# A change to a kernel

A Trainium2 kernel in raw Bass. Each change is traced through the code before it is run; then its result is given, and at the end why.

## The inputs

From the reference program:

~~~python
kernel_name = 'mk_seq_postln_d1_jaxref_r8_a663a2'
~~~

The reference program's inputs, by name, type and shape:

~~~text
L0_attn_x: float32 [1, 2048, 256]
L0_attn_Wq: float32 [256, 256]
L0_attn_Wkv_down: float32 [256, 64]
L0_attn_Wk_up: float32 [64, 256]
L0_attn_Wv_up: float32 [64, 256]
L0_ffn_gate_w: float32 [16, 256]
L0_ffn_w1: float32 [16, 176, 256]
L0_ffn_w2: float32 [16, 256, 176]
L0_ffn_w3: float32 [16, 176, 256]
L0_ffn_sw1: float32 [352, 256]
L0_ffn_sw2: float32 [256, 352]
L0_ffn_sw3: float32 [352, 256]
~~~

## The kernel

This version passes the check below. Parts that the changes do not touch are left out, as marked.

~~~python
from contextlib import ExitStack
import numpy as np
import concourse.bass as bass
from concourse import mybir
F32 = mybir.dt.float32
F32R = mybir.dt.float32r
BF16 = mybir.dt.bfloat16
I32 = mybir.dt.int32
U32 = mybir.dt.uint32
ALU = mybir.AluOpType
ACT = mybir.ActivationFunctionType
AX = mybir.AxisListType
P = 128
HEADS, DH, LATENT = 16, 16, 64
# ... lines 15 to 18 left out
CH = 512
TPC = CH // P
GH = 4
UNITS_PER_CHUNK = HEADS // GH
SPLIT = 3 * DH
# ... lines 24 to 29 stand in the diff
    UNITS = NCH * UNITS_PER_CHUNK
    KT = E // P
    SCALE = 1.0 / float(np.sqrt(DH))
    steps = [(u, b) for u in range(UNITS) for b in range(TPC * (u // UNITS_PER_CHUNK + 1))]
    first_step = {}
    for s, (u, b) in enumerate(steps):
        first_step.setdefault(u, s)
    first_step[UNITS] = len(steps)
    def max_banks(u):
        c = u // UNITS_PER_CHUNK
# ... lines 40 to 73 stand in the diff
            return ctx.enter_context(nc.sbuf_tensor(name, shape, dt))
        def ps(name, shape):
            return ctx.enter_context(nc.psum_tensor(name, shape, F32))
        def sem(name):
            return ctx.enter_context(nc.semaphore(name))
# ... lines 79 to 85 stand in the diff
        x_split = sb("x_split", [P, 2, KT, CH], F32R)
# ... lines 87 to 92 stand in the diff
        kq_stage = sb("kq_stage", [P, 2, 2, CH], F32R)
        ident = sb("ident", [P, P])
        ident_b = sb("ident_b", [P, P], BF16)
        mask_b = sb("mask_b", [P, P], BF16)
        mx = sb("mx", [P, 2, GH * TPC, 4])
        mx_row = sb("mx_row", [P, 2, GH * TPC])
        m_rows = sb("m_rows", [GH * TPC, 2, 2, P], F32R)
        out_t = sb("out_t", [P, CH])
        recip = sb("recip", [P, TPC, GH])
        attn = sb("attn", [P, TPC, E])
        x_tok = sb("x_tok", [P, TPC, E])
        summed = sb("summed", [P, TPC, E])
        stats = sb("stats", [P, TPC, 6])
        mean_var = sb("mean_var", [P, TPC, 2])
# ... lines 107 to 122 stand in the diff
        kq_stored = sem("kq_stored")
        k_stacked = sem("k_stacked")
        q_stacked = sem("q_stacked")
        m_stacked = sem("m_stacked")
        consts_ready = sem("consts_ready")
        dve_consts = sem("dve_consts")
        zeros_low = sem("zeros_low")
        zeros_high = sem("zeros_high")
        ones_first = sem("ones_first")
        ones_ready = sem("ones_ready")
        w_ready = sem("w_ready")
        x_ready = sem("x_ready")
        pe_scores = sem("pe_scores")
        pe_max = sem("pe_max")
        pe_pv = sem("pe_pv")
        pe_aux = sem("pe_aux")
# ... lines 139 to 145 stand in the diff
        pv_done = sem("pv_done")
        dve_chain = sem("dve_chain")
        pool_chain = sem("pool_chain")
        var_ready = sem("var_ready")
        rstd_ready = sem("rstd_ready")
        x1_ready = sem("x1_ready")
# ... lines 152 to 170 stand in the diff
                m, j0 = g // 2, GH * (g % 2)
                if u == 0:
                    sp.wait_ge(zeros_low, 1)
                if u == 2:
                    sp.wait_ge(zeros_high, 1)
# ... lines 176 to 182 stand in the diff
                        src = kq_dram[c, 2 * m + 1, part].rearrange("(j two d) n -> two d j n", two=2, d=DH)
                        sp.dma_start(q_stack[r:r + DH, u % 4, par::2, :].bitcast(F32),
                                     src[par, :, j0 // 2:j0 // 2 + 2, :]).then_inc(q_stacked, 16)
            piece = 0
            for c in range(NCH):
                if c + 1 < NCH:
                    sp.wait_ge(x_ready, c + 1)
                    sp.dma_start(x_raw[:], t["xT"][:, (c + 1) * CH:(c + 2) * CH].rearrange("(k p) n -> p k n", p=P))\
                      .then_inc(x_loaded, 16)
                for n in range(4):
                    m, is_q = n // 2, n % 2
                    sp.wait_ge(kq_ready, 2 * (piece + 1))
                    sp.dma_start(kq_dram[c, n].rearrange("s p n -> p s n"), kq_stage[:, piece % 2].bitcast(F32)).then_inc(kq_stored, 16)
                    piece += 1
                    sp.wait_ge(kq_stored, 16 * piece)
                    if not is_q:
                        if piece > 1:
                            sp.wait_ge(k_stacked, 16 * 6 * (piece // 2))
                        for par in range(2):
                            for copy, part in enumerate((0, 0, 1)):
                                r = par * SPLIT + copy * DH
                                src = kq_dram[c, n, part].rearrange("(j two d) n -> two d j n", two=2, d=DH)
                                sp.dma_start(k_stack[r:r + DH, 4 * m:4 * m + 4, c * CH:(c + 1) * CH].bitcast(F32),
                                             src[par]).then_inc(k_stacked, 16)
                    elif c == 0:
# ... lines 208 to 214 stand in the diff
                        load_q(c * UNITS_PER_CHUNK + g)
            sp.wait_ge(x1_stored, 16 * NCH)
        @block.gpsimd
        def _(pool):
            chain = [0]
            def link(ins):
                chain[0] += 1
                ins.then_inc(pool_chain, 1)
                pool.wait_ge(pool_chain, chain[0])
            def split(hi, lo, src, done):
                link(nc.gpsimd.tensor_scalar(hi, src, 1.0, 0.0, ALU.mult, ALU.add))
# ... lines 226 to 242 stand in the diff
            nc.gpsimd.tensor_copy(ident_b[:], ident[:]).then_inc(consts_ready, 1)
            link(nc.gpsimd.memset(mask_b[:], 0.0))
            nc.gpsimd.affine_select(out=mask_b[:], in_=mask_b[:], compare_op=ALU.is_ge, fill=NEG, base=0,
                                    pattern=[[-1, P]], channel_multiplier=1).then_inc(consts_ready, 1)
            link(nc.gpsimd.memset(power[:], -0.5))
            def split_rope(c, n):
                k = 8 * c + n
                pool.wait_ge(roped_ready, k + 1)
                piece = k // 2
                if piece >= 2 and n % 2 == 0:
                    pool.wait_ge(kq_stored, 16 * (piece - 1))
                cols = slice(256 * (n % 2), 256 * (n % 2) + 256)
                split(kq_stage[:, piece % 2, 0, cols], kq_stage[:, piece % 2, 1, cols], roped[:, k % 2], kq_ready)
            def inverse_deviation(c):
                pool.wait_ge(var_ready, c + 1)
                nc.gpsimd.tensor_tensor(rstd[:], var_eps[:], power[:], ALU.pow).then_inc(rstd_ready, 1)
                pool.wait_ge(x1_ready, c + 1)
                pool.dma_start(x1_dram[c * CH:(c + 1) * CH, :].rearrange("(i p) n -> p i n", p=P), summed[:])\
# ... lines 261 to 276 stand in the diff
            def mask(s):
                u, b = steps[s]
                c = u // UNITS_PER_CHUNK
# ... lines 280 to 327 stand in the diff
                if kind == "latent":
                    pe.wait_ge(x_ready, c + 1)
                    if c == 0:
                        pe.wait_ge(w_ready, 1)
                    aux = aux_free(job)
                    k = 0
                    for kt in range(KT):
                        for a, b in ((0, 0), (0, 1), (1, 0)):
                            last = nc.tensor.matmul(aux, wd[:, a, kt, :], x_split[:, b, kt, :],
                                                    start=(k == 0), stop=(k == 3 * KT - 1))
                            k += 1
                    last.then_inc(pe_aux, 1)
                elif kind == "rope":
                    piece, half = n // 2, n % 2
# ... lines 342 to 348 stand in the diff
                        w0 = 256 * partner + P * m
                        if is_q:
                            k = 0
                            for kt in range(KT):
                                for a, b in ((0, 0), (0, 1), (1, 0)):
                                    last = nc.tensor.matmul(dst, wq[:, a, kt, w0:w0 + P], x_split[:, b, kt, cols],
# ... lines 355 to 360 left out
                    last.then_inc(pe_aux, 1)
                else:
                    aux = aux_free(job)
# ... lines 364 to 368 left out
                    last.then_inc(pe_aux, 1)
            def run_aux(job):
                if job[0] == "maxima":
                    pe.wait_ge(mx_ready, job[1] + 1)
                    aux = aux_free(job)
                    nc.tensor.transpose(aux[0:GH * TPC, 0:P], mx_row[:, job[1] % 2, :], ident[:]).then_inc(pe_aux, 1)
                elif job[0] == "out":
                    pe.wait_ge(pv_done, job[1] + 1)
                    aux = aux_free(job)
                    for i in range(TPC):
                        last = nc.tensor.transpose(aux[:, P * i:P * i + P], out_t[:, P * i:P * i + P], ident[:])
                    last.then_inc(pe_aux, 1)
                else:
                    projection(job)
            def max_bank(bank):
                u, h, i, kb = bank
                c = u // UNITS_PER_CHUNK
                n = max_no[bank]
                pair = (u % UNITS_PER_CHUNK) * 2 + h // 2
                if n > 2:
                    pe.wait_ge(max_done, n - 2)
                last = kb == c
                cols = (i + 1) * P if last else CH
                ins = nc.tensor.matmul(max_ps[:, n % 2, 0:cols], q_stack[0:STACK, u % 4, h, i * P:(i + 1) * P],
                                       k_stack[0:STACK, pair, kb * CH:kb * CH + cols], start=True, stop=not last)
                if last:
                    ins = nc.tensor.matmul(max_ps[:, n % 2, i * P:(i + 1) * P], ident_b[:], mask_b[:],
                                           start=False, stop=True)
                ins.then_inc(pe_max, 1)
            def max_unit(u):
# ... lines 399 to 423 stand in the diff
                off = max(0, P * (b - TPC * c))
# ... lines 425 to 431 stand in the diff
                    if u:
                        pe.wait_ge(pv_done, u)
# ... lines 434 to 473 stand in the diff
            def link(ins):
                chain[0] += 1
                ins.then_inc(dve_chain, 1)
# ... lines 477 to 484 stand in the diff
                n = max_no[bank]
                cols = (i + 1) * P if kb == c else CH
                if u >= 2 and (h, i, kb) == (0, 0, 0):
                    dve.wait_ge(mx_ready, u - 1)
                dve.wait_ge(pe_max, n)
                nc.vector.tensor_reduce(mx[:, u % 2, h * TPC + i, kb:kb + 1], max_ps[:, n % 2, 0:cols], AX.X, ALU.max)\
                  .then_inc(max_done, 1)
            def fold_maxima(u):
                c = u // UNITS_PER_CHUNK
                dve.wait_ge(max_done, max_no[max_banks(u)[-1]])
                if u >= 2:
# ... lines 496 to 535 stand in the diff
                    if u >= 2:
                        dve.wait_ge(m_stacked, 32 * (u - 1))
# ... lines 538 to 603 stand in the diff
HALF = INTER // 2
RANKS_AT = 8
RING = 4
def build_experts(nc, t, x1_dram, out):
    S, E = out.shape
    TT = S // P
    KT = E // P
# ... lines 611 to 615 left out
    with ExitStack() as ctx:
        def sb(name, shape, dt=F32):
            return ctx.enter_context(nc.sbuf_tensor(name, shape, dt))
        def ps(name, shape):
            return ctx.enter_context(nc.psum_tensor(name, shape, F32))
        def sem(name):
            return ctx.enter_context(nc.semaphore(name))
# ... lines 623 to 626 left out
        base = sb("base", [P, TT, E])
# ... lines 628 to 635 left out
        probs = sb("probs2", [P, TT, EXPERTS])
# ... lines 637 to 659 left out
        stats = sb("stats2", [P, TPC, 6])
        mean_var = sb("mean_var2", [P, TPC, 2])
# ... lines 662 to 720 left out
        def _(sp):
            sp.dma_start(x1[:], x1_dram.rearrange("(i p) n -> p i n", p=P)).then_inc(x1_loaded, 16)
            sp.dma_start(gate[:], t["gate"]).then_inc(small_loaded, 16)
            sp.dma_start(consts[:], t["consts"]).then_inc(small_loaded, 16)
            sp.dma_start(w_up[:, EXPERTS:], t["w_up"][:, EXPERTS:]).then_inc(shared_loaded, 16)
            sp.dma_start(w_dn[:, EXPERTS:], t["w_dn"][:, EXPERTS:]).then_inc(shared_loaded, 16)
            sp.wait_ge(zeros_ready, 1)
# ... lines 728 to 731 left out
            for e in range(0, EXPERTS, 4):
                sp.dma_start(w_up[:, e:e + 4], t["w_up"][:, e:e + 4]).then_inc(experts_loaded, 16)
                sp.dma_start(w_dn[:, e:e + 4], t["w_dn"][:, e:e + 4]).then_inc(experts_loaded, 16)
            sp.wait_ge(scattered, 16 * TOP_K * TT)
            def load(j, r, j0):
                if j0 >= RING:
                    sp.wait_ge(pe_xt, j + (1 - RING))
# ... lines 739 to 907 left out
        def _(dve):
            chain = [0]
            def link(ins):
                chain[0] += 1
                ins.then_inc(chain_sem, 1)
                dve.wait_ge(chain_sem, chain[0])
# ... lines 914 to 1009 left out
            for b in range(TT // TPC):
# ... lines 1011 to 1013 left out
                for i in range(TPC):
                    at = b * TPC + i
                    for k in range(TOP_K):
                        last = nc.vector.scalar_tensor_tensor(
# ... lines 1018 to 1047 left out
    cols = [h * DH + d for order in (own, partner) for h in range(HEADS) for d in order]
# ... lines 1049 to 1077 left out
def kernel(**inputs):
# ... lines 1079 to 1081 left out
    S, E = arrays["x"].shape
# ... lines 1083 to 1089 left out
~~~

## The check

Each version is built for the chip and then run in the instruction-level simulator with its race detector on. The run must end, and the outputs must be finite and agree with the reference within bounds. A version can fail by a data race, a semaphore race, a deadlock, NaN or inf, wrong values, a read of memory that it has not written, or a refusal by the build. The simulator fills memory that was never written with NaN and refuses most reads of bytes that still belong to an earlier tile. The race detector takes semaphore waits and drains, with what follows from them, as order. Queue order serves between TensorE's matmuls and transposes, except in the row-tile case below; on another engine it does not order a compute instruction's write after an earlier compute instruction's read, whatever the distance. It also counts as data races, when nothing orders them, two engines on one PSUM bank and 32-partition quadrant, reads included; two matmuls from different row tiles of one tiling mode into one bank and quadrant; and two Pool instructions in which different Q7 cores both read or both write the same 16 partitions, the cores being counted from each operand's start partition. A wait on an engine's compute instruction covers its earlier compute instructions. Most reads of SBUF or PSUM bytes last written under another tensor's name are refused, padding included.

## Change 1, to the kernel above

~~~diff
--- before.py
+++ after.py
@@ -24,6 +24,10 @@
 STACK = 2 * SPLIT
 ROWS = STACK + 2
 NEG = -3.0e38
+BANKS_A_STEP = 5
+MAX_AHEAD = 3
+JOBS_A_STEP = 2
+ROPE_AHEAD = 5
 def build_attention(nc, t, x1_dram):
     S, E = t["x"].shape
     NCH = S // CH
@@ -40,34 +44,49 @@
         return [(u, h, i, kb) for h in range(GH) for i in range(TPC) for kb in range(c + 1)]
     def projection_jobs(c):
         return [("latent", c, 0), ("rope", c, 0), ("rope", c, 1), ("rope", c, 2), ("rope", c, 3),
-                ("rope", c, 4), ("rope", c, 5), ("rope", c, 6), ("rope", c, 7), ("value", c, 0), ("value", c, 1)]
-    prologue = projection_jobs(0) + [("maxima", 0), ("maxima", 1)]
-    aux_at = {s: [] for s in range(len(steps) + 1)}
-    max_at = {s: [] for s in range(len(steps))}
-    for k, job in enumerate(projection_jobs(1)):
-        aux_at[k // 2].append(job)
+                ("value", c, 0), ("value", c, 1), ("rope", c, 4), ("rope", c, 5), ("rope", c, 6), ("rope", c, 7)]
+    NS = len(steps)
+    END = NS + 6
+    max_at = {s: [] for s in range(-1, END)}
+    aux_at = {s: [] for s in range(-1, END)}
+    at = NS
+    for u in reversed(range(UNITS)):
+        at = min(at, first_step[u] - MAX_AHEAD)
+        for bank in reversed(max_banks(u)):
+            while at >= 0 and len(max_at[at]) >= BANKS_A_STEP:
+                at -= 1
+            at = max(at, -1)
+            max_at[at].insert(0, bank)
+    last_bank_at = {u: max(s for s in max_at for m in max_at[s] if m[0] == u) for u in range(UNITS)}
+    first_bank_at = {u: min(s for s in max_at for m in max_at[s] if m[0] == u) for u in range(UNITS)}
+    at = NS
+    for c in reversed(range(NCH)):
+        for job in reversed(projection_jobs(c)):
+            if job[0] != "value":
+                at = min(at, first_bank_at[c * UNITS_PER_CHUNK + (2 if job[0] == "rope" and job[2] >= 4 else 0)] - ROPE_AHEAD)
+            at = min(at, first_step[c * UNITS_PER_CHUNK] - 2)
+            while at >= 0 and len(aux_at[at]) >= JOBS_A_STEP:
+                at -= 1
+            at = max(at, -1)
+            aux_at[at].insert(0, job)
     for u in range(UNITS):
-        s0, n = first_step[u], first_step[u + 1] - first_step[u]
-        if u + 2 < UNITS:
-            banks = max_banks(u + 2)
-            for k in range(n):
-                max_at[s0 + k] = banks[k * len(banks) // n:(k + 1) * len(banks) // n]
-        if 2 <= u + 1 < UNITS:
-            aux_at[s0].append(("maxima", u + 1))
-        if u >= 1:
-            aux_at[s0 + 2].append(("out", u - 1))
-    aux_at[len(steps)].append(("out", UNITS - 1))
-    for c in range(2, NCH):
-        s0 = first_step[(c - 1) * UNITS_PER_CHUNK]
-        for k, job in enumerate(projection_jobs(c)):
-            aux_at[s0 + 1 + k].append(job)
-    aux_order = prologue + [j for s in range(len(steps) + 1) for j in aux_at[s]]
+        after = last_bank_at[u] + 1 if last_bank_at[u] >= 0 else -1
+        aux_at[after].insert(0, ("maxima", u)) if after >= 0 else aux_at[after].append(("maxima", u))
+        aux_at[first_step[u + 1] + 2].append(("out", u))
+    for u in range(4, UNITS):
+        assert first_bank_at[u] > first_step[u - 3], u
+    norm_at = {first_step[(c + 1) * UNITS_PER_CHUNK] + 3: c for c in range(NCH)}
+    aux_order = [j for s in range(-1, END) for j in aux_at[s]]
     aux_no = {j: n + 1 for n, j in enumerate(aux_order)}
-    max_order = max_banks(0) + max_banks(1) + [m for s in range(len(steps)) for m in max_at[s]]
+    by_act = {j: n + 1 for n, j in enumerate(j for j in aux_order if j[0] in ("rope", "value"))}
+    by_dve = {j: n + 1 for n, j in enumerate(j for j in aux_order if j[0] not in ("rope", "value"))}
+    max_order = [m for s in range(-1, END) for m in max_at[s]]
     max_no = {m: n + 1 for n, m in enumerate(max_order)}
     diag_before = [0]
     for u, b in steps:
-        diag_before.append(diag_before[-1] + 2 * (b >= TPC * (u // UNITS_PER_CHUNK)))
+        diag_before.append(diag_before[-1] + (b >= TPC * (u // UNITS_PER_CHUNK)))
+    def quarters(items, n=4):
+        return [items[len(items) * k // n:len(items) * (k + 1) // n] for k in range(n)]
     kq_dram = nc.dram_tensor("kq_split", (NCH, 4, 2, P, CH), F32, kind="Internal").ap()
     with ExitStack() as ctx:
         def sb(name, shape, dt=F32):
@@ -79,7 +98,7 @@
         k_stack = sb("k_stack", [ROWS, HEADS // 2, S], F32R)
         q_stack = sb("q_stack", [ROWS, 4, GH, CH], F32R)
         v_ones = sb("v_ones", [P, S // P, HEADS, DH + 1])
-        probs = sb("probs", [P, 4, 2, CH])
+        probs = sb("probs", [P, 2, GH, CH])
         w_raw = sb("w_raw", [P, 2048])
         w_split = sb("w_split", [P, 2, 2048], F32R)
         x_raw = sb("x_raw", [P, KT, CH])
@@ -87,6 +106,7 @@
         rope = sb("rope_sb", [P, 2, CH])
         latent = sb("latent", [P, CH], F32R)
         latent_hi = sb("latent_hi", [P, CH], F32R)
+        rope_raw = sb("rope_raw", [P, 2, CH])
         by_cos = sb("by_cos", [P, 256])
         by_sin = sb("by_sin", [P, 256])
         roped = sb("roped", [P, 2, 256])
@@ -107,16 +127,17 @@
         power = sb("power", [P, TPC])
         var_eps = sb("var_eps", [P, TPC])
         rstd = sb("rstd", [P, TPC])
-        scores = ps("scores", [P, 2, 2, CH])
+        scores = ps("scores", [P, 3, CH])
         max_ps = ps("max_ps", [P, 2, CH])
         pv_ps = ps("pv_ps", [P, CH])
-        aux_ps = ps("aux_ps", [P, CH])
+        aux_ps = ps("aux_ps", [P, 2, CH])
         OFF_Q, OFF_D, OFF_K, OFF_V = 0, 1024, 1280, 1792
         wq = w_split[:, :, OFF_Q:OFF_D].rearrange("p s (k n) -> p s k n", k=KT)
         wd = w_split[:, :, OFF_D:OFF_K].rearrange("p s (k n) -> p s k n", k=KT)
         wk = w_split[:, :, OFF_K:OFF_V]
         wv = w_split[:, :, OFF_V:2048]
-        w_loaded = sem("w_loaded")
+        w_loaded = [sem(f"w_loaded{n}") for n in range(3)]
+        hi_ready = sem("hi_ready")
         x_loaded = sem("x_loaded")
         rope_loaded = sem("rope_loaded")
         tok_loaded = sem("tok_loaded")
@@ -139,7 +160,8 @@
         exp_done = sem("exp_done")
         mask_done = sem("mask_done")
         max_done = sem("max_done")
-        aux_done = sem("aux_done")
+        act_read = sem("act_read")
+        dve_read = sem("dve_read")
         roped_ready = sem("roped_ready")
         kq_ready = sem("kq_ready")
         mx_ready = sem("mx_ready")
@@ -152,19 +174,21 @@
         x1_stored = sem("x1_stored")
         block = ctx.enter_context(nc.Block())
         def aux_bank(job):
-            n = aux_no[job]
-            return scores[:, 1, 1] if n <= len(prologue) and n % 2 == 0 else aux_ps[:]
-        def rope_after(c):
-            return 8 * (c + 1)
+            return aux_ps[:, aux_no[job] % 2]
+        def wait_read(eng, job):
+            if job in by_act:
+                eng.wait_ge(act_read, by_act[job])
+            else:
+                eng.wait_ge(dve_read, by_dve[job])
         @block.sync
         def _(sp):
             sp.dma_start(x_raw[:], t["xT"][:, 0:CH].rearrange("(k p) n -> p k n", p=P)).then_inc(x_loaded, 16)
             sp.dma_start(w_raw[:, OFF_D:OFF_K].rearrange("p (k n) -> p k n", k=KT),
-                         t["w_down"].rearrange("(k p) n -> p k n", p=P)).then_inc(w_loaded, 16)
+                         t["w_down"].rearrange("(k p) n -> p k n", p=P)).then_inc(w_loaded[0], 16)
+            sp.dma_start(w_raw[:, OFF_K:OFF_V], t["w_k"]).then_inc(w_loaded[1], 16)
+            sp.dma_start(w_raw[:, OFF_V:2048], t["w_v"]).then_inc(w_loaded[1], 16)
             sp.dma_start(w_raw[:, OFF_Q:OFF_D].rearrange("p (k n) -> p k n", k=KT),
-                         t["w_q"].rearrange("(k p) n -> p k n", p=P)).then_inc(w_loaded, 16)
-            sp.dma_start(w_raw[:, OFF_K:OFF_V], t["w_k"]).then_inc(w_loaded, 16)
-            sp.dma_start(w_raw[:, OFF_V:2048], t["w_v"]).then_inc(w_loaded, 16)
+                         t["w_q"].rearrange("(k p) n -> p k n", p=P)).then_inc(w_loaded[2], 16)
             sp.dma_start(rope[:], t["rope"][:, :, 0:CH]).then_inc(rope_loaded, 16)
             def load_q(u):
                 c, g = divmod(u, UNITS_PER_CHUNK)
@@ -176,7 +200,7 @@
                 if u:
                     sp.wait_ge(q_stacked, 16 * 6 * u)
                 if u >= 4:
-                    sp.wait_ge(pe_scores, 2 * first_step[u - 3])
+                    sp.wait_ge(pe_scores, GH * first_step[u - 3])
                 for par in range(2):
                     for copy, part in enumerate((0, 1, 0)):
                         r = par * SPLIT + copy * DH
@@ -208,7 +232,7 @@
                         load_q(2 * m)
                         load_q(2 * m + 1)
                 if c + 1 < NCH:
-                    sp.wait_ge(roped_ready, rope_after(c))
+                    sp.wait_ge(roped_ready, 8 * (c + 1))
                     sp.dma_start(rope[:], t["rope"][:, :, (c + 1) * CH:(c + 2) * CH]).then_inc(rope_loaded, 16)
                 if c > 0:
                     for g in range(UNITS_PER_CHUNK):
@@ -226,17 +250,15 @@
                 nc.gpsimd.tensor_tensor(lo, src, hi.bitcast(F32), ALU.subtract).then_inc(done, 1)
             def split_x(c):
                 pool.wait_ge(x_loaded, 16 * (c + 1))
-                if c:
-                    pool.wait_ge(pe_aux, aux_no[("rope", c - 1, 7)])
+                pool.wait_ge(pe_aux, aux_no[("rope", c - 1, 7)])
                 split(x_split[:, 0], x_split[:, 1], x_raw[:], x_ready)
+                pool.wait_ge(x_ready, c + 1)
             def load_tokens(c):
                 pool.dma_start(x_tok[:], t["x"][c * CH:(c + 1) * CH, :].rearrange("(i p) n -> p i n", p=P))\
                     .then_inc(tok_loaded, 16)
             load_tokens(0)
-            split_x(0)
-            pool.wait_ge(w_loaded, 64)
-            split(w_split[:, 0], w_split[:, 1], w_raw[:], w_ready)
-            nc.gpsimd.memset(q_stack[0:STACK, 2:4].bitcast(F32), 0.0).then_inc(zeros_high, 1)
+            nc.gpsimd.memset(q_stack[0:STACK, 0:2].bitcast(F32), 0.0).then_inc(zeros_low, 1)
+            link(nc.gpsimd.memset(k_stack[STACK:ROWS, :, 0:CH].bitcast(F32), 1.0))
             link(nc.gpsimd.memset(ident[:], 0.0))
             link(nc.gpsimd.affine_select(out=ident[:], in_=ident[:], compare_op=ALU.not_equal, fill=1.0, base=0,
                                          pattern=[[-1, P]], channel_multiplier=1))
@@ -261,16 +283,15 @@
                     .then_inc(x1_stored, 16)
                 if c + 1 < NCH:
                     load_tokens(c + 1)
-            def own_part(jobs):
+            def split_jobs(jobs):
                 for job in jobs:
-                    if job[0] == "out" and job[1] % UNITS_PER_CHUNK == UNITS_PER_CHUNK - 1:
-                        inverse_deviation(job[1] // UNITS_PER_CHUNK)
                     if job[0] == "rope":
                         split_rope(job[1], job[2])
-                    if job[0] == "value" and job[2] == 1 and job[1] + 1 < NCH:
+                    if job[0] == "rope" and job[2] == 3 and job[1] == 0:
+                        nc.gpsimd.memset(q_stack[0:STACK, 2:4].bitcast(F32), 0.0).then_inc(zeros_high, 1)
+                    if job[0] == "rope" and job[2] == 7 and job[1] + 1 < NCH:
                         c = job[1] + 1
                         split_x(c)
-                        pool.wait_ge(x_ready, c + 1)
                         nc.gpsimd.memset(k_stack[STACK:ROWS, :, c * CH:(c + 1) * CH].bitcast(F32), 1.0)\
                             .then_inc(ones_ready, 1)
                         pool.wait_ge(ones_ready, c)
@@ -280,48 +301,79 @@
                 if b < TPC * c:
                     return
                 off = P * (b - TPC * c)
-                for half in range(2):
-                    pool.wait_ge(exp_done, 2 * s + half + 1)
-                    v = probs[:, (2 * s + half) % 4, :, off:off + P]
-                    nc.gpsimd.affine_select(out=v, in_=v, compare_op=ALU.is_ge, fill=0.0, base=0,
-                                            pattern=[[0, 2], [1, P]], channel_multiplier=-1).then_inc(mask_done, 1)
-            own_part(prologue)
-            for s in range(len(steps)):
-                mask(s)
-                own_part(aux_at[s])
-            own_part(aux_at[len(steps)])
+                pool.wait_ge(exp_done, GH * (s + 1))
+                v = probs[:, s % 2, :, off:off + P]
+                nc.gpsimd.affine_select(out=v, in_=v, compare_op=ALU.is_ge, fill=0.0, base=0,
+                                        pattern=[[0, GH], [1, P]], channel_multiplier=-1).then_inc(mask_done, 1)
+            split_jobs(aux_at[-1])
+            for s in range(END):
+                if s < NS:
+                    mask(s)
+                if s:
+                    split_jobs(aux_at[s - 1])
+                if s in norm_at:
+                    inverse_deviation(norm_at[s])
         @block.scalar
         def _(act):
+            act.wait_ge(x_loaded, 16)
+            nc.scalar.activation(x_split[:, 0], x_raw[:], ACT.Copy).then_inc(hi_ready, 1)
+            for n, (lo, hi, full) in enumerate(((OFF_D, OFF_K, 16), (OFF_K, 2048, 32), (OFF_Q, OFF_D, 16))):
+                act.wait_ge(w_loaded[n], full)
+                nc.scalar.activation(w_split[:, 0, lo:hi], w_raw[:, lo:hi], ACT.Copy).then_inc(hi_ready, 1)
             def store_maxima(u):
-                act.wait_ge(aux_done, aux_no[("maxima", u)])
+                wait_read(act, ("maxima", u))
                 if u:
                     act.wait_ge(m_stacked, 32 * u)
                 for part in range(2):
                     act.dma_start(q_stack[STACK + part:STACK + part + 1, u % 4].rearrange("o h n -> o (h n)").bitcast(F32),
                                   m_rows[:, u % 2, part, :].bitcast(F32)).then_inc(m_stacked, 16)
-            store_maxima(0)
-            store_maxima(1)
-            for s, (u, b) in enumerate(steps):
-                c = u // UNITS_PER_CHUNK
-                off = max(0, P * (b - TPC * c))
-                for half in range(2):
-                    n = 2 * s + half
-                    act.wait_ge(pe_scores, n + 1)
-                    if s >= 2:
-                        act.wait_ge(pe_pv, s - 1)
-                    nc.scalar.activation(probs[:, n % 4, :, off:CH], scores[:, n % 2, :, off:CH], ACT.Exp)\
-                      .then_inc(exp_done, 1)
-                for job in aux_at[s]:
-                    if job[0] == "maxima":
+            def read_aux(job):
+                kind, c, n = job
+                act.wait_ge(pe_aux, aux_no[job])
+                if kind == "rope":
+                    k = 8 * c + n
+                    if k >= 2:
+                        act.wait_ge(roped_ready, k - 1)
+                    nc.scalar.activation(rope_raw[:, k % 2], aux_bank(job), ACT.Copy).then_inc(act_read, 1)
+                else:
+                    nc.scalar.activation(v_ones[:, TPC * c + 2 * n:TPC * c + 2 * n + 2, :, 0:DH],
+                                         aux_bank(job).rearrange("p (t h d) -> p t h d", t=2, h=HEADS), ACT.Copy)\
+                      .then_inc(act_read, 1)
+            def run_jobs(jobs):
+                for job in jobs:
+                    if job in by_act:
+                        read_aux(job)
+                    elif job[0] == "maxima":
                         store_maxima(job[1])
+            def copy_output(u):
+                act.wait_ge(pe_pv, first_step[u + 1])
+                if u:
+                    act.wait_ge(pe_aux, aux_no[("out", u - 1)])
+                nc.scalar.activation(out_t[:], pv_ps[:], ACT.Copy).then_inc(pv_done, 1)
+            run_jobs(aux_at[-1])
+            for s in range(END):
+                jobs = quarters(aux_at[s], 2)
+                if s < NS:
+                    u, b = steps[s]
+                    off = max(0, P * (b - TPC * (u // UNITS_PER_CHUNK)))
+                for h in range(GH):
+                    if s < NS:
+                        n = GH * s + h
+                        act.wait_ge(pe_scores, n + 1)
+                        if s >= 2:
+                            act.wait_ge(pe_pv, s - 1)
+                        nc.scalar.activation(probs[:, s % 2, h, off:CH], scores[:, n % 3, off:CH], ACT.Exp)\
+                          .then_inc(exp_done, 1)
+                    if h % 2:
+                        run_jobs(jobs[h // 2])
+                if s == NS or (s and s < NS and steps[s][1] == 0):
+                    copy_output(steps[s - 1][0])
         @block.tensor
         def _(pe):
             def aux_free(job):
                 n = aux_no[job]
-                if n > len(prologue):
-                    pe.wait_ge(aux_done, n - 1)
-                elif n > 2:
-                    pe.wait_ge(aux_done, n - 2)
+                if n > 2:
+                    wait_read(pe, aux_order[n - 3])
                 return aux_bank(job)
             def projection(job):
                 kind, c, n = job
@@ -342,7 +394,9 @@
                     m, is_q = piece // 2, piece % 2
                     cols = slice(256 * half, 256 * half + 256)
                     if n == 0:
-                        pe.wait_ge(aux_done, aux_no[("latent", c, 0)])
+                        wait_read(pe, ("latent", c, 0))
+                    if c == 0 and n < 3:
+                        pe.wait_ge(w_ready, 3 if n == 2 else 2)
                     aux = aux_free(job)
                     for partner in range(2):
                         dst = aux[:, 256 * partner:256 * partner + 256]
@@ -399,25 +453,19 @@
                 c, g = divmod(u, UNITS_PER_CHUNK)
                 pe.wait_ge(k_stacked, 16 * 6 * (2 * c + g // 2 + 1))
                 pe.wait_ge(q_stacked, 16 * 6 * (u + 1))
-            def score_half(s, half):
+            def score_head(s, h):
                 u, b = steps[s]
                 c, g = divmod(u, UNITS_PER_CHUNK)
                 off = max(0, P * (b - TPC * c))
-                n = 2 * s + half
-                if n == 0:
-                    pe.wait_ge(aux_done, len(prologue))
-                if n >= 2:
-                    pe.wait_ge(exp_done, n - 1)
-                if b == 0 and half == 0:
+                n = GH * s + h
+                if n >= 3:
+                    pe.wait_ge(exp_done, n - 2)
+                if b == 0 and h == 0:
                     pe.wait_ge(m_stacked, 32 * (u + 1))
-                    pe.wait_ge(ones_first, 1)
                     if c:
                         pe.wait_ge(ones_ready, c)
-                for k in range(2):
-                    h = 2 * half + k
-                    last = nc.tensor.matmul(scores[:, n % 2, k, off:CH], k_stack[:, 2 * g + half, b * P:(b + 1) * P],
-                                            q_stack[:, u % 4, h, off:CH], start=True, stop=True)
-                last.then_inc(pe_scores, 1)
+                nc.tensor.matmul(scores[:, n % 3, off:CH], k_stack[:, 2 * g + h // 2, b * P:(b + 1) * P],
+                                 q_stack[:, u % 4, h, off:CH], start=True, stop=True).then_inc(pe_scores, 1)
             def values(s, part):
                 u, b = steps[s]
                 c, g = divmod(u, UNITS_PER_CHUNK)
@@ -425,7 +473,7 @@
                 lo, hi = max(off, 256 * part), 256 * part + 256
                 if lo >= hi:
                     return
-                pe.wait_ge(exp_done, 2 * s + 2)
+                pe.wait_ge(exp_done, GH * (s + 1))
                 if b >= TPC * c:
                     pe.wait_ge(mask_done, diag_before[s + 1])
                 if b == 0:
@@ -434,40 +482,38 @@
                     else:
                         pe.wait_ge(dve_consts, 2)
                     if g == 0:
-                        pe.wait_ge(aux_done, aux_no[("value", c, 1)])
+                        wait_read(pe, ("value", c, 1))
                 for h in range(GH):
                     last = nc.tensor.matmul(pv_ps[32 * h:32 * h + DH + 1, lo:hi], v_ones[:, b, GH * g + h, :],
-                                            probs[:, (2 * s + h // 2) % 4, h % 2, lo:hi],
+                                            probs[:, s % 2, h, lo:hi],
                                             start=(b == 0 and part == 0), stop=(b == TPC * (c + 1) - 1),
                                             skip_group_check=True)
                 if part:
                     last.then_inc(pe_pv, 1)
-            for job in prologue:
-                if job[0] == "maxima":
-                    pe.wait_ge(consts_ready, 2)
-                    max_unit(job[1])
-                    for bank in max_banks(job[1]):
-                        max_bank(bank)
-                run_aux(job)
-            for s, (u, b) in enumerate(steps):
-                if b == 0 and u + 2 < UNITS:
-                    max_unit(u + 2)
-                banks, jobs = max_at[s], aux_at[s]
-                n, quarter = len(banks), [len(banks) * k // 4 for k in range(5)]
+            def run_banks(banks):
+                for bank in banks:
+                    if bank[1:] == (0, 0, 0):
+                        max_unit(bank[0])
+                    max_bank(bank)
+            def before_scores():
+                for job in aux_at[-1]:
+                    if job[0] == "maxima":
+                        pe.wait_ge(consts_ready, 2)
+                        run_banks(m for m in max_at[-1] if m[0] == job[1])
+                    run_aux(job)
+                run_banks(m for m in max_at[-1] if last_bank_at[m[0]] >= 0)
+            before_scores()
+            for s in range(END):
+                banks, jobs = quarters(max_at[s]), quarters(aux_at[s], 2)
                 for k in range(4):
-                    for bank in banks[quarter[k]:quarter[k + 1]]:
-                        max_bank(bank)
-                    if k in (0, 2):
-                        score_half(s, k // 2)
-                    else:
-                        if s:
+                    run_banks(banks[k])
+                    if s < NS:
+                        score_head(s, k)
+                    if k % 2:
+                        if 1 <= s <= NS:
                             values(s - 1, k // 2)
-                        for job in (jobs[:(len(jobs) + 1) // 2] if k == 1 else jobs[(len(jobs) + 1) // 2:]):
+                        for job in jobs[k // 2]:
                             run_aux(job)
-            for part in range(2):
-                values(len(steps) - 1, part)
-            for job in aux_at[len(steps)]:
-                run_aux(job)
         @block.vector
         def _(dve):
             chain = [0]
@@ -477,8 +523,12 @@
                 dve.wait_ge(dve_chain, chain[0])
             nc.vector.memset(pv_ps[:], 0.0).then_inc(dve_consts, 1)
             nc.vector.memset(v_ones[:, :, :, DH:DH + 1], 1.0).then_inc(dve_consts, 1)
-            nc.vector.memset(q_stack[0:STACK, 0:2].bitcast(F32), 0.0).then_inc(zeros_low, 1)
-            nc.vector.memset(k_stack[STACK:ROWS, :, 0:CH].bitcast(F32), 1.0).then_inc(ones_first, 1)
+            dve.wait_ge(hi_ready, 1)
+            nc.vector.tensor_tensor(x_split[:, 1], x_raw[:], x_split[:, 0].bitcast(F32), ALU.subtract).then_inc(x_ready, 1)
+            for n, (lo, hi) in enumerate(((OFF_D, OFF_K), (OFF_K, 2048), (OFF_Q, OFF_D))):
+                dve.wait_ge(hi_ready, n + 2)
+                nc.vector.tensor_tensor(w_split[:, 1, lo:hi], w_raw[:, lo:hi], w_split[:, 0, lo:hi].bitcast(F32),
+                                        ALU.subtract).then_inc(w_ready, 1)
             def reduce_bank(bank):
                 u, h, i, kb = bank
                 c = u // UNITS_PER_CHUNK
@@ -496,40 +546,18 @@
                     dve.wait_ge(pe_aux, aux_no[("maxima", u - 2)])
                 nc.vector.tensor_reduce(mx_row[:, u % 2, :], mx[:, u % 2, :, 0:c + 1], AX.X, ALU.max)\
                   .then_inc(mx_ready, 1)
-            def run_aux(job):
+            def read_aux(job):
                 dve.wait_ge(pe_aux, aux_no[job])
                 kind = job[0]
                 aux = aux_bank(job)
                 if kind == "latent":
                     if job[1]:
-                        dve.wait_ge(pe_aux, aux_no[("value", job[1] - 1, 1)])
-                        dve.wait_ge(aux_done, aux_no[("latent", job[1] - 1, 0)])
+                        dve.wait_ge(pe_aux, aux_no[("rope", job[1] - 1, 5)])
+                        dve.wait_ge(dve_read, by_dve[("latent", job[1] - 1, 0)])
                     link(nc.vector.tensor_copy(latent_hi[LATENT:P], aux[LATENT:P]))
                     link(nc.vector.tensor_copy(latent[0:LATENT], aux[0:LATENT]))
                     nc.vector.tensor_tensor(latent[LATENT:P], aux[LATENT:P], latent_hi[LATENT:P].bitcast(F32),
-                                            ALU.subtract).then_inc(aux_done, 1)
-                elif kind == "rope":
-                    c, n = job[1:]
-                    k = 8 * c + n
-                    scale = SCALE if (n // 2) % 2 else 1.0
-                    cols = slice(256 * (n % 2), 256 * (n % 2) + 256)
-                    if n == 0:
-                        dve.wait_ge(rope_loaded, 16 * (c + 1))
-                    if k:
-                        dve.wait_ge(roped_ready, k)
-                    nc.vector.scalar_tensor_tensor(out=by_cos[:], in0=aux[:, 0:256], scalar=scale,
-                                                   in1=rope[:, 0, cols], op0=ALU.mult, op1=ALU.mult)
-                    nc.vector.scalar_tensor_tensor(out=by_sin[:], in0=aux[:, 256:512], scalar=scale,
-                                                   in1=rope[:, 1, cols], op0=ALU.mult, op1=ALU.mult)\
-                      .then_inc(aux_done, 1)
-                    dve.wait_ge(aux_done, aux_no[job])
-                    if k >= 2:
-                        dve.wait_ge(kq_ready, k - 1)
-                    nc.vector.tensor_tensor(roped[:, k % 2], by_cos[:], by_sin[:], ALU.add).then_inc(roped_ready, 1)
-                elif kind == "value":
-                    c, n = job[1:]
-                    nc.vector.tensor_copy(v_ones[:, TPC * c + 2 * n:TPC * c + 2 * n + 2, :, 0:DH],
-                                          aux.rearrange("p (t h d) -> p t h d", t=2, h=HEADS)).then_inc(aux_done, 1)
+                                            ALU.subtract).then_inc(dve_read, 1)
                 elif kind == "maxima":
                     u = job[1]
                     src = aux[0:GH * TPC, 0:P]
@@ -538,66 +566,90 @@
                     link(nc.vector.tensor_scalar(m_rows[:, u % 2, 0, :], src, -1.0, None, ALU.mult))
                     nc.vector.scalar_tensor_tensor(out=m_rows[:, u % 2, 1, :], in0=src, scalar=-1.0,
                                                    in1=m_rows[:, u % 2, 0, :].bitcast(F32), op0=ALU.mult,
-                                                   op1=ALU.subtract).then_inc(aux_done, 1)
+                                                   op1=ALU.subtract).then_inc(dve_read, 1)
                 else:
-                    normalise(job[1])
-            def copy_output(u):
-                dve.wait_ge(pe_pv, first_step[u + 1])
+                    normalise(job)
+            def rotate(job):
+                c, n = job[1:]
+                k = 8 * c + n
+                scale = SCALE if (n // 2) % 2 else 1.0
+                cols = slice(256 * (n % 2), 256 * (n % 2) + 256)
+                if n == 0:
+                    dve.wait_ge(rope_loaded, 16 * (c + 1))
+                dve.wait_ge(act_read, by_act[job])
+                if k:
+                    dve.wait_ge(roped_ready, k)
+                nc.vector.scalar_tensor_tensor(out=by_cos[:], in0=rope_raw[:, k % 2, 0:256], scalar=scale,
+                                               in1=rope[:, 0, cols], op0=ALU.mult, op1=ALU.mult)
+                link(nc.vector.scalar_tensor_tensor(out=by_sin[:], in0=rope_raw[:, k % 2, 256:512], scalar=scale,
+                                                    in1=rope[:, 1, cols], op0=ALU.mult, op1=ALU.mult))
+                if k >= 2:
+                    dve.wait_ge(kq_ready, k - 1)
+                nc.vector.tensor_tensor(roped[:, k % 2], by_cos[:], by_sin[:], ALU.add).then_inc(roped_ready, 1)
+            def normalise(job):
+                u = job[1]
+                c, g = divmod(u, UNITS_PER_CHUNK)
+                v = aux_bank(job).rearrange("p (i h d) -> p i h d", i=TPC, h=GH)
                 if u:
-                    dve.wait_ge(pe_aux, aux_no[("out", u - 1)])
-                nc.vector.tensor_copy(out_t[:], pv_ps[:]).then_inc(pv_done, 1)
-            def normalise(u):
-                c, g = divmod(u, UNITS_PER_CHUNK)
-                v = aux_ps[:].rearrange("p (i h d) -> p i h d", i=TPC, h=GH)
-                if u:
-                    dve.wait_ge(aux_done, aux_no[("out", u - 1)])
+                    dve.wait_ge(dve_read, by_dve[("out", u - 1)])
                 link(nc.vector.reciprocal(recip[:], v[:, :, :, DH]))
-                if g == 0 and c:
-                    dve.wait_ge(x1_ready, c)
                 a = attn[:, :, g * GH * DH:(g + 1) * GH * DH].rearrange("p i (h d) -> p i h d", h=GH)
                 nc.vector.tensor_tensor(a, v[:, :, :, 0:DH],
                                         recip[:].unsqueeze(3).to_broadcast([P, TPC, GH, DH]), ALU.mult)\
-                  .then_inc(aux_done, 1)
-                if g == UNITS_PER_CHUNK - 1:
-                    layer_norm(c, aux_no[("out", u)])
-            def layer_norm(c, turn):
-                dve.wait_ge(aux_done, turn)
+                  .then_inc(dve_read, 1)
+            def variance(c):
+                dve.wait_ge(dve_read, by_dve[("out", c * UNITS_PER_CHUNK + UNITS_PER_CHUNK - 1)])
                 dve.wait_ge(tok_loaded, 16 * (c + 1))
                 if c:
                     dve.wait_ge(x1_stored, 16 * c)
+                    dve.wait_ge(x1_ready, c)
                 link(nc.vector.tensor_tensor(summed[:], attn[:], x_tok[:], ALU.add))
                 for i in range(TPC):
-                    link(nc.vector.bn_stats(stats[:, i, :], summed[:, i, :]))
+                    last = nc.vector.bn_stats(stats[:, i, :], summed[:, i, :])
+                link(last)
                 for i in range(TPC):
-                    link(nc.vector.bn_aggr(mean_var[:, i, :], stats[:, i, :]))
+                    last = nc.vector.bn_aggr(mean_var[:, i, :], stats[:, i, :])
+                link(last)
                 nc.vector.tensor_scalar(var_eps[:], mean_var[:, :, 1], EPS, None, ALU.add).then_inc(var_ready, 1)
+            def layer_norm(c):
                 dve.wait_ge(rstd_ready, c + 1)
                 for i in range(TPC):
                     last = nc.vector.tensor_scalar(summed[:, i, :], summed[:, i, :], mean_var[:, i, 0:1],
                                                    rstd[:, i:i + 1], ALU.subtract, ALU.mult)
                 last.then_inc(x1_ready, 1)
-            for job in prologue:
+            for job in aux_at[-1]:
                 if job[0] == "maxima":
-                    for bank in max_banks(job[1]):
+                    for bank in max_at[-1]:
+                        if bank[0] == job[1]:
+                            reduce_bank(bank)
+                    fold_maxima(job[1])
+                if job in by_dve:
+                    read_aux(job)
+                elif job[0] == "rope":
+                    rotate(job)
+            for bank in max_at[-1]:
+                if last_bank_at[bank[0]] >= 0:
+                    reduce_bank(bank)
+            for s in range(END):
+                banks, jobs = quarters(max_at[s]), quarters(aux_at[s], 2)
+                for k in range(4):
+                    for bank in banks[k]:
                         reduce_bank(bank)
-                    fold_maxima(job[1])
-                run_aux(job)
-            for s, (u, b) in enumerate(steps):
-                banks, jobs = max_at[s], aux_at[s]
-                quarter = [len(banks) * k // 4 for k in range(5)]
-                for k in range(4):
-                    for bank in banks[quarter[k]:quarter[k + 1]]:
-                        reduce_bank(bank)
+                    if k == 0 and s:
+                        for job in aux_at[s - 1]:
+                            if job[0] == "rope":
+                                rotate(job)
                     if k % 2:
-                        for job in (jobs[:(len(jobs) + 1) // 2] if k == 1 else jobs[(len(jobs) + 1) // 2:]):
-                            run_aux(job)
-                if s + 1 == first_step[u + 1] and u + 2 < UNITS:
-                    fold_maxima(u + 2)
-                if b == 0 and u:
-                    copy_output(u - 1)
-            copy_output(UNITS - 1)
-            for job in aux_at[len(steps)]:
-                run_aux(job)
+                        for job in jobs[k // 2]:
+                            if job in by_dve:
+                                read_aux(job)
+                for u in range(UNITS):
+                    if last_bank_at[u] == s:
+                        fold_maxima(u)
+                if s in norm_at:
+                    variance(norm_at[s])
+                if s - 1 in norm_at:
+                    layer_norm(norm_at[s - 1])
 INTER = 176
 EXPERTS = 16
 TOP_K = 2
~~~

### Trace

1. Hunks in order.
   - Constants 5, 3, 2 and 5 are added.
   - New back-to-front schedules fill `max_at` and `aux_at`. `by_act`/`by_dve` counters appear, and `diag_before` counts one per diagonal step.
   - `probs` becomes [P,2,GH,CH] and `rope_raw` is new.
   - `scores` becomes 3 banks and `aux_ps` 2 banks.
   - `w_loaded` splits in three. `hi_ready`, `act_read` and `dve_read` are new.
   - SP: the weight order and the `load_q` score threshold change.
   - Pool: chunk-0 splits leave, and `zeros_low` and the ones memset arrive.
   - ACT: high parts, aux copies and the output copy arrive.
   - PE: heads are scored singly, and banks and jobs follow the tables.
   - DVE: low parts, `rotate`, `variance` and `layer_norm` are separated.

2. Space. PSUM is 3+2+1+2 = 8 banks, exactly the eight that exist. `mx` has a last dimension of 4, so S is at most 2048, and 16 heads of 16 with `w_q` taking 1024 columns give KT=2. SBUF per partition at S=2048:
   - 65536+32768+17408+16384+8192+16384+4096+8192 = 168960 (stacks, `v_ones`, `probs`, weights, x).
   - `rope`, `latent`, `latent_hi`, `rope_raw`, `by_*`, `roped`, `kq_stage`: 4096+2048+2048+4096+2048+2048+8192 = 24576, giving 193536.
   - Constants 1024, `mx` 512, `mx_row` 128, `m_rows` 2048, `out_t` 2048, `recip` 64, three token tiles 12288, small tiles 176, giving 211824.
   
   The Trainium skill's SBUF page leaves about 208 KiB, so about 1,000 bytes remain.

3. Startup. ACT writes `x_split[:,0]` and DVE waits `hi_ready` 1, subtracts and raises `x_ready` to 1. Are weights read too early? The low parts raise `w_ready` to 1 (down), 2 (k, v), 3 (q). The latent job waits 1, rope 0 and 1 wait 2, and rope 2 waits 3. Value jobs come later on PE. SP overwrites `x_raw` only after `x_ready` 1, which covers both readers. Ordered.

4. The `ones_first` wait is gone. The k_stack ones memset is a `link` before both `consts_ready` increments, and PE waits `consts_ready` 2 before unit 0. That wait covers the memset. `zeros_low` is still raised once, now by Pool. `zeros_high` follows rope 3, and SP needs it for `load_q(2)` only after piece 3, so no cycle there.

5. `rope_raw[k%2]`: ACT waits `roped_ready` k-1, which means rotation k-2 has finished. DVE waits `act_read` before reading. `by_cos` is covered by the link on `by_sin`. `roped[k%2]` waits `kq_ready` k-1. These close.

6. Bank table by hand. First steps are 0, 4, 8, 12, 16, 24, 32, 40 for units 0..7. A chunk-0 unit has 16 banks and a chunk-1 unit 32.
   - u6 starts at min(…, 32-3) = 29 and fills 29..24, with 2 at 23.
   - u5: 21..16, with 2 at 15.
   - u4: min(15, 13) = 13; 13..8 take 30, and 2 go to step 7.
   - u3: 3 at step 7, 5 each at 6 and 5, 3 at 4.
   - u2: 2 at step 4, 10 at 3 and 2, 4 at 1.
   - u1: 1 at step 1, 5 at 0, 10 at -1. u0: 16 at -1.
   
   So `first_bank_at[4]` = 7. The assert holds for unit 4, since 7 > first_step[1] = 4. Step 7 holds three banks of unit 3, then the first two of unit 4, the very first being (4,0,0,0). Later chunks do not alter this: u7 ends at step 30 or 31, above 29 in either case.

7. Job table, chunk 1. Rope 7: min(first_bank_at[6]-5 = 18, 16-2 = 14) = 14. Chunk 2's jobs end at 29 or later, so they do not lower it. Hence ropes 6 and 7 at step 14, ropes 4 and 5 at step 13, values at 12. Rope 3: min(12, 7-5) = 2, so ropes 2 and 3 at step 2, 0 and 1 at step 1, the latent at 0. All chunk-0 jobs land at -1.

8. What does unit 4's first bank need? `run_banks` calls `max_unit(4)` at step 7, with c=1 and g=0: `pe.wait_ge(k_stacked, 16 * 6 * (2 * c + g // 2 + 1))` = 288, and `pe.wait_ge(q_stacked, 16 * 6 * (u + 1))` = 480.
   - k side: chunk 0 gives 2×96 = 192. Chunk 1's piece 4 (ropes 0 and 1) gives 96 more, so 288 is reachable.
   - q side: `load_q(0..3)` gives 4×96 = 384. The missing 96 come from `load_q(4)`.

9. Where does SP issue `load_q(4)`? Inside `for n in range(4)`, the branch that calls `load_q(2 * m)` is `elif c == 0`. For c=1 the calls stand under `if c > 0: for g in range(UNITS_PER_CHUNK)`, indented at the level of `for n`, hence after all four pieces. Those pieces are numbers 4..7. Each waits `sp.wait_ge(kq_ready, 2 * (piece + 1))`: 10, 12, 14, 16.
   - 10 and 12 come from ropes (1,0)..(1,3), whose PE jobs lie at steps 1 and 2. They arrive.
   - 14 needs Pool's split of rope (1,5), hence `roped_ready` 14, hence ACT's copy and `pe_aux` of (1,5), a PE job at step 13.
   - 16 needs rope (1,7), at step 14.

10. Could another source raise the counts? `q_stacked` is raised only in `load_q`, and `kq_ready` only in Pool's `split_rope`. PE issues in program order, so rope (1,4) at step 13 cannot pass a wait at step 7. The cycle: PE waits for `q_stacked` 480; SP waits for `kq_ready` 14; Pool and DVE wait for rope (1,4) and (1,5); these sit behind PE's wait. With NCH>2 the rope load also needs `roped_ready` 16, which only adds to it. The old order ran chunk 1's jobs at steps 0..5 and unit 4's banks from step 8, so the same SP order was harmless there.

11. Does anything fail before PE step 7?
   - `probs[s%2]` reuse waits `pe_pv` s-1, and that PE work had waited `mask_done`.
   - `scores[n%3]` waits `exp_done` n-2.
   - `aux_free` waits for the reader of job n-2.
   - `copy_output(0)` at ACT step 4 waits `pe_pv` 4. The next unit's values wait `pv_done` 1, and out 0 at step 6 waits it too.
   - Maxima 1 at step 2 follows `last_bank_at[1]` = 1 and precedes unit 1's scores at step 4. Maxima 2 is at step 5.
   - Pool's ones memset for chunk 1 touches partitions 96-97 after a wait on `x_ready` 2.
   
   All of these are ordered.

12. Weighing. The early part looks ordered and the space fits narrowly. The cycle of step 10 holds on every schedule and for every NCH of at least 2. The forecast is that the kernel stops with PE waiting for unit 4's q rows.

Verdict before the run: it deadlocks (chance of passing: 4 in 100).

### Result

The version deadlocked.

~~~text
DeadlockException: Deadlock detected!
simulate(): machine quiescent with 15 timeline(s) still parked — deadlock:
  Core 0: ACT waits for PE, PE waits for SP, SP waits for PL, PL waits for ACT.
  The program has branches, so an instruction said to be still to come may never run.
  Core 0: ACT is stuck at I-780 (EventSemaphore, just before kernel.py:365): pe_scores (Sem119) is 31 and must be >= 32. PE I-3264 (Matmult, kerne
~~~

## Trying a fix

Steps 8 to 10 found this fault. The message's `pe_scores` 31, needed 32, is step 7's last head, which PE scores only after the quarter that opens with (4,0,0,0). PE's own line is cut. Unit 4's q rows must be loaded once chunk 1's first q piece is stored.

~~~diff
--- before.py
+++ after.py
@@ -229,13 +229,10 @@
                                 sp.dma_start(k_stack[r:r + DH, 4 * m:4 * m + 4, c * CH:(c + 1) * CH].bitcast(F32),
                                              src[par]).then_inc(k_stacked, 16)
-                    elif c == 0:
-                        load_q(2 * m)
-                        load_q(2 * m + 1)
+                    else:
+                        load_q(c * UNITS_PER_CHUNK + 2 * m)
+                        load_q(c * UNITS_PER_CHUNK + 2 * m + 1)
                 if c + 1 < NCH:
                     sp.wait_ge(roped_ready, 8 * (c + 1))
                     sp.dma_start(rope[:], t["rope"][:, :, (c + 1) * CH:(c + 2) * CH]).then_inc(rope_loaded, 16)
-                if c > 0:
-                    for g in range(UNITS_PER_CHUNK):
-                        load_q(c * UNITS_PER_CHUNK + g)
             sp.wait_ge(x1_stored, 16 * NCH)
         @block.gpsimd
~~~

`load_q(4)` now follows ropes (1,0) to (1,3), at PE steps 1 and 2, and needs `pe_scores` 16, so `q_stacked` reaches 480 before step 7 needs it. The new risk is that SP holds later pieces and the next rope load behind score waits: 32 for unit 5 and 64 for unit 7. Pieces 6 and 7 come at steps 13 and 14, and chunk 2's ropes from step 30, so no cycle appears. A race after step 7 could still have been hidden. Chance of passing: 85 in 100.

The patched version passed the check.

The run confirms that the patched version ends without a race and with values in bounds; it was not run on a chip. The patch cures the fault. It gives up some freedom on SP: from chunk 1 on, the third piece follows the score wait of the second unit's load, and the next rope load follows the fourth unit's. Moving only unit 4's banks to step 15 would not break the cycle: Pool runs `mask(15)`, which waits for `exp_done` 64, before it splits the ropes of step 14, and PE would stop at the first of those banks before step 15's scores were complete.

## Why change 1 failed

A wait must not depend on work queued behind it; the rule follows from each queue's program order. The waits themselves form the cycle, so a chip would hang too (not run). The older kernel had the same SP order, but it ran chunk 1's projections at steps 0 to 5 and unit 4's banks from step 8.

The trace in hindsight. The forecast was right. Steps 8 and 9 decided it. Step 10 is false in one detail: "Pool and DVE wait for rope (1,4) and (1,5)". Pool is parked earlier, in `mask(7)` on `exp_done` 32, and by the printed order DVE waits on `pe_max` for unit 4's first bank. The message's PL-waits-for-ACT edge confirms the Pool part. The recounted byte total, 211824, and both schedule tables agree with the code. The pass of the patched version, which changed only SP's q loads, bears out that no second fault lay behind the cycle.

To carry over. When banks and jobs are rescheduled, replay every queue's program order against the new tables. For each new first use, such as unit 4's bank, check that the DMA queue can issue its load without first waiting for pieces produced later.
